# A change to a kernel

A Trainium2 kernel in raw Bass. Each change is traced through the code before it is run; then its result is given, and at the end why.

## The inputs

From the reference program:

~~~python
kernel_name = 'mk_xattn_ffn_d4_seqx_r8_194e41'
~~~

The reference program's inputs, by name, type and shape:

~~~text
x: float32 [64, 128, 128]
ctx_1024: float32 [64, 120, 128]
fside_BxSxS2_0: float32 [64, 128, 120]
mask_Bx1xSxS2_ik1: int32 [64, 1, 128, 120]
mask_BxSxS2_bk1: bool [64, 128, 120]
L0_xattn_Wq: float32 [128, 128]
L0_xattn_bq: float32 [128]
L0_xattn_Wk: float32 [128, 128]
L0_xattn_bk: float32 [128]
L0_xattn_Wv: float32 [128, 128]
L0_xattn_bv: float32 [128]
L0_xattn_Wo: float32 [128, 128]
L0_xattn_bo: float32 [128]
L0_xattn_distance_scaling: float32 []
L0_ffn_weight: float32 [128, 128]
L1_xattn_W_q: float32 [128, 128]
L1_xattn_b_q: float32 [128]
L1_xattn_W_k: float32 [128, 128]
L1_xattn_b_k: float32 [128]
L1_xattn_W_v: float32 [128, 128]
L1_xattn_b_v: float32 [128]
L1_xattn_W_o: float32 [128, 128]
L1_xattn_b_o: float32 [128]
L1_ffn_w1: float32 [512, 128]
L1_ffn_conv_w: float32 [512, 1, 3]
L1_ffn_conv_b: float32 [512]
L1_ffn_w2: float32 [128, 512]
L2_xattn_Wq: float32 [128, 128]
L2_xattn_Wk: float32 [128, 128]
L2_xattn_Wv: float32 [128, 128]
L2_xattn_Wo: float32 [128, 128]
L2_xattn_bo: float32 [128]
L2_ffn_W1: float32 [8, 128, 512]
L2_ffn_b1: float32 [8, 512]
L2_ffn_W2: float32 [8, 512, 128]
L2_ffn_b2: float32 [8, 128]
L3_xattn_Wq: float32 [128, 128]
L3_xattn_bq: float32 [128]
L3_xattn_Wk: float32 [128, 128]
L3_xattn_bk: float32 [128]
L3_xattn_Wv: float32 [128, 128]
L3_xattn_bv: float32 [128]
L3_ffn_ln1_weight: float32 [128]
L3_ffn_ln1_bias: float32 [128]
L3_ffn_ln2_weight: float32 [128]
L3_ffn_ln2_bias: float32 [128]
L3_ffn_qkv_weight: float32 [256, 128]
L3_ffn_proj_weight: float32 [128, 128]
L3_ffn_router_weight: float32 [128, 8]
L3_ffn_moe_w1: float32 [8, 128, 512]
L3_ffn_moe_w2: float32 [8, 512, 128]
~~~

## The kernel

This version passes the check below. Parts that the changes do not touch are left out, as marked.

~~~python
from contextlib import ExitStack
import numpy as np
import concourse.bass as bass
from concourse import mybir
F32 = mybir.dt.float32
BF16 = mybir.dt.bfloat16
F16 = mybir.dt.float16
I32 = mybir.dt.int32
U32 = mybir.dt.uint32
U8 = mybir.dt.uint8
ALU = mybir.AluOpType
ACT = mybir.ActivationFunctionType
AX = mybir.AxisListType
P = 128
NB = 64
NC = 120
NH = 16
DH = P // NH
HG = 4
NG = NH // HG
# ... lines 21 to 29 left out
NIN, NOUT = 4, 4
NQ = 4
QB = NB // NQ
# ... lines 33 to 40 left out
def build(nc, d, out):
    with ExitStack() as ctx:
        def sb(name, shape, dt=F32):
            return ctx.enter_context(nc.sbuf_tensor(name, shape, dt))
# ... lines 45 to 51 left out
        ident, hada, onesf = cpack[:, 0:P], cpack[:, P:2 * P], cpack[:, 2 * P:3 * P]
        groupmask, inmask = cpack[:, 3 * P:3 * P + NG], cpack[:, 3 * P + NG:3 * P + NG + HG]
        descend = cpack[:, 3 * P + NG + HG:3 * P + NG + HG + NE]
        behind = cpack[:, 3 * P + NG + HG + NE:3 * P + NG + HG + NE + 2]
        first_slot = cpack[:, 3 * P + NG + HG + NE + 2:3 * P + NG + HG + 2 * NE + 2]
        expert_no = cpack[:, 3 * P + NG + HG + 2 * NE + 2:3 * P + NG + HG + 3 * NE + 2]
        token_row = cpack[:, 3 * P + NG + HG + 3 * NE + 2:]
        identb = sb("identb", [P, P], BF16)
        causal4 = sb("causal4", [P, 2, 4, P], BF16)
# ... lines 61 to 67 stand in the diff
        rows = sb("rows", [P, 2, P])
        stats = sb("stats", [P, NB, 6])
        rstd = sb("rstd", [P, NB])
        nmr = sb("nmr", [P, NB])
        t1 = sb("t1", [P, NB])
# ... lines 73 to 82 stand in the diff
        vpad = sb("vpad", [P, 2, HG, P])
        negmax = sb("negmax", [P, 2, NH])
        mparts = sb("mparts", [P, 2, P], BF16)
# ... lines 86 to 92 stand in the diff
        workb = ffb[:, 0, :].rearrange("p (a n) -> p a n", a=4)
        qT = ffb[:, 1, :].rearrange("p (a n) -> p a n", a=4)
        ff_flat = ffb[:, :, :].rearrange("p a n -> p (a n)")
        dist4 = ff_flat[:, 0:24 * NC].rearrange("p (b c n) -> p b c n", b=2, c=4)
        mask4_raw = ff_flat[:, 0:16 * NC].bitcast(I32).rearrange("p (b c n) -> p b c n", b=2, c=4)
        mask4_u8 = ff_flat[:, 0:4 * NC].bitcast(U8).rearrange("p (b c n) -> p b c n", b=2, c=4)
        mask4 = ff_flat[:, 16 * NC:24 * NC].rearrange("p (b c n) -> p b c n", b=2, c=4)
# ... lines 100 to 122 left out
        hid = ex[:, :, :].rearrange("p a (c n) -> p a c n", c=FC)
        ra, rb, rc_, rd = (work[:, k, :].rearrange("p (s e) -> p s e", e=NE) for k in range(4))
        selbf = workb[:, 0, :]
        ps = ctx.enter_context(nc.psum_tensor("ps", [P, 8, 512], F32))
# ... lines 127 to 134 stand in the diff
        b_dram = nc.dram_tensor("b_dram", [NB, P, 3 * NC], BF16, kind="Internal").ap()
        slots = nc.dram_tensor("slots", [NE * CAP, ROW], F32, kind="Internal").ap()
        z = nc.dram_tensor("z", [NZ, P], F32, kind="Internal").ap()
# ... lines 138 to 144 stand in the diff
        S = {n: ctx.enter_context(nc.semaphore(n)) for n in names}
        ATT = [0, 1, 2, 3, 4]
        USES = {n: ATT for n in names}
        USES.update({n: [0, 1, 2, 3] for n in ("xn_ready", "xbo_ready", "ctx_in0", "ctx_in1")})
        USES.update({n: [0, 1, 3] for n in ("bias_ready",)})
# ... lines 150 to 155 stand in the diff
        USES.update({n: [10, 11] for n in ("f_mm", "f_q", "f_qT", "f_qTs", "f_out", "f_nrm", "f_o")})
        USES.update({n: [11] for n in ("f_act", "f_scale")})
        def nth(name, s, i, k=1, n=1):
            return (USES[name].index(s) * NB + i) * n + k
        def nth_dma(name, s, t):
            return 16 * (USES[name].index(s) * (NB // 2) + t + 1)
        def bc(ap, n):
            return ap.unsqueeze(1).to_broadcast([ap.shape[0], n, ap.shape[1]])
        def bl(ap, n):
            return ap.unsqueeze(2).to_broadcast([ap.shape[0], ap.shape[1], n])
        def high(ap):
            return ap.bitcast(BF16).rearrange("p (n two) -> p n two", two=2)[:, :, 1]
        def item(I, k):
            t, j = I
            return t + (j + k) // 2, (j + k) % 2
        def num(I):
            return 2 * I[0] + I[1]
        def at(tensor, i):
            if isinstance(i, int):
                return tensor[:, i, :]
            return tensor[:, bass.ds(i, 1), :].rearrange("p a n -> p (a n)")
# ... lines 177 to 198 left out
        def _(sp):
            sp.dma_start(cpack[:], d["cpack"]).then_inc(S["consts_in"], 16)
            sp.dma_start(h_all[:, 32:42, :], d["bpack"]).then_inc(S["consts_in"], 16)
            sp.dma_start(h_all[:, 42:42 + HG, :], d["selpack"]).then_inc(S["consts_in"], 16)
# ... lines 203 to 214 left out
            sp.dma_start(ex[0:3, 1, 0:FF], d["convb"].to_broadcast([3, FF])).then_inc(S["weights_in"], 16)
            sp.dma_start(b1c[:], d["b1c"]).then_inc(S["weights_in"], 16)
            sp.dma_start(b2c[:], d["b2c"]).then_inc(S["weights_in"], 16)
            for c in range(4):
                part = slice(c * NB // 4, (c + 1) * NB // 4)
                sp.dma_start(logs[:, part, :], d["dist"][part].rearrange("b q k -> q b k")
                             ).then_inc(S[f"dist_in{c}"], 16)
            sp.dma_start(w1_sb[:], d["L2_W1"].rearrange("e p f -> p e f")).then_inc(S["moe_w_in"], 16)
            for e in range(NE):
                sp.dma_start(w2_sb[:, e, :, :],
                             d["L2_W2"][e].rearrange("(c p) n -> p c n", p=P)).then_inc(S["moe_w_in"], 16)
# ... lines 226 to 232 stand in the diff
                    for r in range(4):
                        sp.dma_start(raw[32 * r:32 * r + 32, j, :, :],
                                     src[bass.ds(num(I), 1)].rearrange("a (c i) k -> i (a c) k", c=4)
                                     ).then_inc(S[f"bias_in{j}"], 16)
                if s == 4:
                    for c in range(2):
                        sp.dma_start(xn[c * NB:(c + 1) * NB, j, :],
                                     u_dram[:, bass.ds(2 * num(I) + c, 1), :].rearrange("s a n -> s (a n)")
                                     ).then_inc(S[f"u_in{j}"], 16)
            def attention(s):
                if s:
                    sp.wait_ge(S["stage_go"], GO[s])
                sp.dma_start(wm[:], d["wm"][s].rearrange("m p n -> p m n")).then_inc(S["stage_w_in"], 16)
                sp.dma_start(rows[:], d["rows"][s].unsqueeze(0).to_broadcast([P, 2, P])).then_inc(S["stage_w_in"], 16)
# ... lines 247 to 250 left out
                def bias_out(I):
                    t, j = I
                    sp.wait_ge(S["bias3_ready"], nth("bias3_ready", s, num(I)))
                    sp.sem_inc(S["sp_step"], 1)
                    sp.dma_start(b_dram[bass.ds(num(I), 1)].rearrange("a q n -> (a q) n"),
                                 bparts[:, j, :, :].rearrange("p m n -> p (m n)")).then_inc(S[f"b_out{j}"], 16)
                def bias_back(I, used):
                    t, j = I
                    if used:
                        sp.wait_ge(S["b_ready"], nth("b_ready", s, num(I) - 2))
                        sp.sem_inc(S["sp_step"], 1)
                    sp.wait_ge(S[f"b_out{j}"], nth_dma("b_out0", s, t))
                    for r in range(4):
                        sp.dma_start(dist4[32 * r:32 * r + 32, j, :, :],
                                     b_dram[bass.ds(num(I), 1)].rearrange("a (c i) n -> i (a c) n", c=4)
                                     ).then_inc(S[f"b4_in{j}"], 16)
                if s == 0:
                    bias_out((0, 0))
                    bias_out((0, 1))
                    bias_back((0, 0), False)
                    bias_out((1, 0))
# ... lines 272 to 278 stand in the diff
                    sp.sem_inc(S["sp_step"], 1)
                    att_loads(s, item(I, 2))
                reload((0, 0))
                def body(I, has):
                    if has(3):
                        reload(item(I, 1))
# ... lines 285 to 291 left out
                def store_y(I):
                    sp.wait_ge(S["x_done"], nth("x_done", s, num(I)))
                    sp.sem_inc(S["sp_step"], 1)
# ... lines 295 to 313 left out
            sp.dma_start(rows[:], d["rows"][5].unsqueeze(0).to_broadcast([P, 2, P])).then_inc(S["stage_w_in"], 16)
# ... lines 315 to 319 left out
            for j in range(2):
                sp.wait_ge(S[f"y_out{j}"], 2 * nth_dma("y_out0", 4, NB // 2 - 1))
            sp.dma_start(rows[:], d["rows"][6].unsqueeze(0).to_broadcast([P, 2, P])).then_inc(S["stage_w_in"], 16)
# ... lines 323 to 346 left out
        def _(pe):
# ... lines 348 to 351 left out
            def attention(s):
                nk = nkeys(s)
                def bias4(j, part=0):
# ... lines 355 to 358 left out
                    return causal4[:, 0 if s == 2 else 1, :, 0:nk]
                def turn(I, first=False):
                    t, j = I
                    i = num(I)
                    if not first:
                        pe.wait_ge(S["q_ready"], nth("q_ready", s, i - 1))
# ... lines 365 to 383 stand in the diff
                    t, j = I
                    pe.matmul(v_ps[0:nk, :], kv_src(j), wm[:, 2, :], start=True, stop=True
                              ).then_inc(S["vproj_ready"], 1)
                def scores_by_query(I, first, half):
                    t, j = I
                    i = num(I)
                    if half == 0:
                        pe.wait_ge(S["q_ready"], nth("q_ready", s, i))
                        pe.wait_ge(S["k_ready"], nth("k_ready", s, i))
                        if s in (1, 3):
                            pe.wait_ge(S["bias_ready"], nth("bias_ready", s, i))
                        if s == 0:
                            pe.wait_ge(S[f"b4_in{j}"], 4 * nth_dma("b4_in0", s, t))
                    if half or not first:
                        pe.wait_ge(S["max_ready"], nth("max_ready", s, i, 2 * half, NG))
                    pe.sem_inc(S["pe_step"], 1)
                    for m in range(4):
                        for c in range(2):
                            of = slice((2 * half + c) * 32, (2 * half + c) * 32 + 32)
                            pe.matmul(a_ps[c][32 * m:32 * m + 32, 0:HG * nk], identb[of, of], bc(bias4(j)[of, m, :], HG),
                                      start=True, stop=False, skip_group_check=True)
                    for c in range(2):
                        g = 2 * half + c
                        of = slice(g * 32, g * 32 + 32)
                        pe.matmul(a_ps[c][:, 0:HG * nk], high(qs[of, j, :]), high(kblk[of, j, 0:HG * nk]),
                                  start=False, stop=True, skip_group_check=True).then_inc(S["a_ready"], 1)
                def turn_max(I):
                    t, j = I
                    pe.wait_ge(S["mparts_ready"], nth("mparts_ready", s, num(I), 2, 2))
                    pe.transpose(mT_ps, mparts[:, j, :], identb[:]).then_inc(S["mT_out"], 1)
                def bank(g):
                    return b_ps[g // 2][0:nk, (g % 2) * 512:(g % 2) * 512 + 512]
                def scores_by_key(I, first):
                    t, j = I
                    i = num(I)
                    if not first:
                        pe.wait_ge(S["e_ready"], nth("e_ready", s, i - 1, 2, 2))
                    parts = 3 if s == 0 else 1
                    for part in range(parts):
                        for m in range(4):
                            for g in range(NG):
                                of = slice(g * 32, g * 32 + 32)
# ... lines 426 to 432 stand in the diff
                            pe.matmul(bank(g)[:, k * P:(k + 1) * P], kblk[of, j, k * nk:(k + 1) * nk], qs[of, j, :],
                                      start=False, stop=False, skip_group_check=True)
                def less_max(I):
                    t, j = I
                    pe.wait_ge(S["mT_ready"], nth("mT_ready", s, num(I)))
                    for k in range(HG):
                        for g in range(NG):
                            of = slice(g * 32, g * 32 + 32)
# ... lines 441 to 505 stand in the diff
            def wait4(name, s, t, j, back_by=0):
                pe.wait_ge(S[name], nth(name, s, 4 * t + j - back_by))
            def hadamard_ffn():
                def four(name, I, k=3):
                    pe.wait_ge(S[name], nth(name, 10, 4 * num(I) + k))
                def turn(I, used):
                    if used:
                        four("f_xT", item(I, -1))
                    for k in range(4):
                        four("f_nrm", I, k)
                        pe.transpose(ps[:, 0, k * P:(k + 1) * P], nrm4[:, I[1], k, :], ident).then_inc(S["f_T"], 1)
# ... lines 517 to 549 left out
            def conv_ffn():
                def turn(I, used):
                    for k in range(2):
                        pair("f_xn", I, k)
                        if used and not k:
                            pair("f_xT", item(I, -1))
                        pe.transpose(ps[:, 6, k * P:(k + 1) * P], xn[:, 2 * I[1] + k, :], ident
                                     ).then_inc(S["f_T"], 1)
                def conv(I, used):
                    for k in range(2):
# ... lines 560 to 564 left out
                        for tap in range(3):
                            mm = pe.matmul(ps[:, j, :], xqT[:, j, tap:tap + P], wconv[:, tap, :],
                                           start=False, stop=tap == 2)
                        mm.then_inc(S["f_mm"], 1)
                def turn_hidden(I, used):
                    for k in range(2):
# ... lines 571 to 573 left out
                        for c in range(FC):
                            mm = pe.transpose(ps[:, 4, 256 * k + 64 * c:256 * k + 64 * c + 64].bitcast(BF16),
                                              workb[:, 2 * I[1] + k, c * P:(c + 1) * P], identb[:])
                        mm.then_inc(S["f_qT"], 1)
                def down(I, used):
                    for k in range(2):
# ... lines 580 to 582 left out
                        for c in range(FC):
                            mm = pe.matmul(ps[:, 5, k * P:(k + 1) * P], qT[:, 2 * I[1] + k, c * P:(c + 1) * P],
                                           w2q[:, c, :], start=c == 0, stop=c == FC - 1)
                        mm.then_inc(S["f_out"], 1)
# ... lines 587 to 597 left out
            def expert_ffn():
                def turn(t, bank):
                    for j in range(4):
                        wait4("f_xn", 12, t, j)
                        if bank is None:
                            wait4("f_xT", 12, t, j, 4)
                        elif not j:
                            wait4("f_xT", 12, t, 3, 4)
                        o = ps[:, j, 0:P] if bank is None else ps[:, bank, j * P:(j + 1) * P]
                        pe.transpose(o, xn[:, j, :], ident).then_inc(S["f_T"], 1)
# ... lines 608 to 626 left out
                def down(u):
# ... lines 628 to 630 left out
                    for c in range(FC):
                        pe.wait_ge(S["f_gelu"], u * FC + c + 1)
                        mm = pe.matmul(ps[:, 4 + u % 2, :], w2_sb[:, e, c, :], hid[:, u % 2, c, :],
                                       start=c == 0, stop=c == FC - 1)
                    mm.then_inc(S["f_down"], 1)
# ... lines 636 to 648 left out
            def moe():
                for c in range(NQ):
                    logits(c)
                    of = ps[:, 4 + c % 2, :]
# ... lines 653 to 658 left out
                def turn(g):
                    pe.wait_ge(S[f"slot_in{g % NIN}"], 16 * (g // NIN + 1))
                    if g >= 2:
                        pe.wait_ge(S["m_xg"], g - 1)
                    for j in range(4):
                        mm = pe.transpose(ps[:, 6 + g % 2, j * P:(j + 1) * P], slot_in[:, g % NIN, j, 0:P], ident)
                    mm.then_inc(S["m_T"], 1)
# ... lines 666 to 672 left out
                def down(g):
# ... lines 674 to 677 left out
                    for r in range(4):
                        for c in range(FC):
                            mm = pe.matmul(ps[:, 4 + g % 2, r * P:(r + 1) * P], hid[:, g % 2, c, r * P:(r + 1) * P],
                                           w2_sb[:, e, c, :], start=c == 0, stop=c == FC - 1)
                    mm.then_inc(S["f_down"], 1)
# ... lines 683 to 691 left out
            def logits(c):
                if c >= 2:
                    pe.wait_ge(S["routed"], c - 1)
                for t in range(c * QB // 4, (c + 1) * QB // 4):
                    for j in range(4):
                        wait4("f_xn", 13, t, j)
                        wait4("f_xT", 13, t, j, 4)
                        pe.transpose(ps[:, j, 0:P], at(xT_all, 4 * t + j), ident).then_inc(S["f_T"], 1)
# ... lines 700 to 714 left out
        def _(act):
# ... lines 716 to 718 left out
            def attention(s):
                nk = nkeys(s)
# ... lines 721 to 728 stand in the diff
                    act.activation(qs[:, j, :], front[:, 0:P], ACT.Identity, bias=qbias[:, s:s + 1],
                                   scale=QSCALE[s]).then_inc(S["q_ready"], 1)
                def copy_max(I):
# ... lines 732 to 737 stand in the diff
                    act.activation(ex[0:nk, j, c * 1024:(c + 1) * 1024], b_ps[c][0:nk, :], ACT.Exp
                                   ).then_inc(S["e_ready"], 1)
                def norm_in(I, wait=True):
# ... lines 741 to 743 left out
                    if wait:
                        act.wait_ge(S["T_ready"], nth("T_ready", s, num(I) - 2))
                    act.activation(xn[:, j, :], at(x, num(I)), ACT.Identity, bias=col(nmr, num(I)),
                                   scale=col(rstd, num(I))).then_inc(S["xn_ready"], 1)
                def body(I, has):
                    if has(1):
# ... lines 750 to 759 stand in the diff
                norm_in((0, 0), False)
                norm_in((0, 1), False)
# ... lines 762 to 766 left out
            def turned(s, dst):
                def f(t):
                    for j in range(4):
                        act.wait_ge(S["f_T"], nth("f_T", s, 4 * t + j))
                        act.copy(dst(t, j), ps[:, j, 0:P]).then_inc(S["f_xT"], 1)
                return f
            def hadamard_ffn():
                def four(name, I, k=3):
                    act.wait_ge(S[name], nth(name, 10, 4 * num(I) + k))
                def body(I, has):
# ... lines 777 to 784 left out
                    if has(2):
                        far = item(I, 2)
# ... lines 787 to 789 left out
                        for k in range(4):
                            act.copy(nT4[:, far[1], k, :], ps[:, 0, k * P:(k + 1) * P]).then_inc(S["f_xT"], 1)
# ... lines 792 to 800 left out
            def conv_ffn():
# ... lines 802 to 810 left out
                def body(I, has):
                    if has(3):
                        norm(item(I, 3), has(1))
                    if has(1):
                        nxt = item(I, 1)
# ... lines 816 to 828 left out
                    if has(2):
                        far = item(I, 2)
# ... lines 831 to 838 left out
            def expert_ffn():
                act.wait_ge(S["stage_go"], GO[12])
                act.wait_ge(S["cleared"], 32)
                copy = turned(12, lambda t, j: at(xT_all, 4 * t + j))
                with act.Fori(0, NB // 8) as t:
                    copy(t)
                for u in range(2 * NE):
# ... lines 846 to 851 left out
                    if u < NE:
                        t = NB // 8 + u
                        act.wait_ge(S["f_T"], nth("f_T", 12, 4 * t + 3))
                        for j in range(4):
                            act.copy(at(xT_all, 4 * t + j), ps[:, 6, j * P:(j + 1) * P]).then_inc(S["f_xT"], 1)
            def hidden_in():
                def norm(dst, src, done):
                    with act.Fori(0, NB // 8) as t:
                        for j in range(8):
                            i = 8 * t + j
                            act.activation(at(dst, i), at(src, i), ACT.Identity, bias=col(nmr, i),
                                           scale=col(rstd, i)).then_inc(S[done], 1)
# ... lines 864 to 868 left out
            def moe():
                copy = turned(13, lambda t, j: work[:, j, 0:P])
# ... lines 871 to 877 left out
                for c in range(NQ):
# ... lines 879 to 882 left out
                    first, last = c * QB // 4, (c + 1) * QB // 4
# ... lines 884 to 924 left out
        def _(dve):
            chain = [0]
            def link(ins):
                chain[0] += 1
                ins.then_inc(S["dve_step"], 1)
                dve.wait_ge(S["dve_step"], chain[0])
            class Loop:
# ... lines 932 to 934 left out
                def turn(self, t):
                    self.t, self.k = t, 0
# ... lines 937 to 975 left out
            dve.tensor_copy(causal4[:].rearrange("p a c n -> p (a c) n"), h_all[:, 32:40, :])
            dve.tensor_copy(trib[:], h_all[:, 40, :])
# ... lines 978 to 987 stand in the diff
            link(dve.scalar_tensor_tensor(dscale[:], dscale[:], -1.0, dscale[:], ALU.mult, ALU.min))
            for c in range(2):
# ... lines 990 to 1021 left out
            def attention(s):
                nk = nkeys(s)
                def keys(I):
                    t, j = I
                    dve.wait_ge(S["proj_ready"], nth("proj_ready", s, num(I)))
                    dve.wait_ge(S["q_ready"], nth("q_ready", s, num(I)))
                    dve.scalar_tensor_tensor(
                        kblk[:, j, 0:HG * nk].rearrange("p (a n) -> p a n", a=HG), bc(front[:, P:P + nk], HG),
                        cols[:, 2 * s + 1:2 * s + 2], bl(inmask, nk), ALU.add, ALU.mult
                    ).then_inc(S["k_ready"], 1)
# ... lines 1032 to 1042 stand in the diff
                    i = num(I)
                    for g in groups:
                        dve.wait_ge(S["a_ready"], nth("a_ready", s, i, g + 1, NG))
                        dve.tensor_reduce(negmax[:, j, HG * g:HG * g + HG],
                                          a_ps[g % 2][:, 0:HG * nk].rearrange("p (a n) -> p a n", a=HG),
                                          AX.X, ALU.max, negate=True).then_inc(S["max_ready"], 1)
                def max_parts(I):
                    t, j = I
                    i = num(I)
                    dve.wait_ge(S["max_ready"], nth("max_ready", s, i, NG, NG))
# ... lines 1053 to 1055 left out
                    if s == 3:
                        dve.tensor_scalar(hi, whole, -MASKED / 2, None, ALU.min).then_inc(S["mparts_ready"], 1)
                        dve.wait_ge(S["mparts_ready"], nth("mparts_ready", s, i, 1, 2))
                        dve.scalar_tensor_tensor(low, whole, -MASKED / 2, hi, ALU.min, ALU.subtract
                                                 ).then_inc(S["mparts_ready"], 1)
                    else:
                        dve.tensor_copy(hi, whole).then_inc(S["mparts_ready"], 1)
                        dve.wait_ge(S["mparts_ready"], nth("mparts_ready", s, i, 1, 2))
                        dve.tensor_tensor(low, whole, hi, ALU.subtract).then_inc(S["mparts_ready"], 1)
# ... lines 1065 to 1091 stand in the diff
                    i = num(I)
                    if s < 4:
                        dve.wait_ge(S["x_done"], nth("x_done", s, i))
# ... lines 1095 to 1106 stand in the diff
                        if s == 4 and has(-4):
# ... lines 1108 to 1119 stand in the diff
                if s < 4:
                    chain[0] += NB
                    dve.wait_ge(S["dve_step"], chain[0])
# ... lines 1123 to 1180 left out
            def conv_ffn():
# ... lines 1182 to 1211 left out
                def add_out(I):
                    j = 2 * I[1]
                    for k in range(2):
# ... lines 1215 to 1217 left out
                        dve.scalar_tensor_tensor(at(x, i), ps[:, 5, k * P:(k + 1) * P], sc[:, j + k, 3:4],
                                                 at(x, i), ALU.mult, ALU.add).then_inc(S["f_o"], 1)
# ... lines 1220 to 1232 left out
            def expert_ffn():
                def norm(t):
                    for j in range(4):
                        dve.wait_ge(S["f_T"], nth("f_T", 12, 4 * t + j - 4))
                        normalise(xn[:, j, :], 4 * t + j).then_inc(S["f_xn"], 1)
                L = Loop(NB // 4, 8)
                def add_back(t):
# ... lines 1240 to 1245 left out
                    dve.sem_inc(S["f_back"], 4)
# ... lines 1247 to 1285 left out
            def moe():
# ... lines 1287 to 1391 left out
                for g in range(NGR):
# ... lines 1393 to 1396 left out
                    dve.tensor_tensor(y_out[:, g % NOUT, :, :], ps[:, 4 + g % 2, :].rearrange("p (a n) -> p a n", a=4),
                                      bl(pick_c[:, g % NOUT, 1, :], P), ALU.mult).then_inc(S["m_y"], 1)
# ... lines 1399 to 1427 left out
        def _(pool):
            def settled():
                pool.sem_inc(S["pool_step"], 1)
            def attention(s):
                nk = nkeys(s)
                def bias(I, used):
# ... lines 1434 to 1437 left out
                    if s == 0:
                        if used:
                            pool.wait_ge(S[f"b_out{j}"], nth_dma("b_out0", s, t - 1))
                        pool.wait_ge(S["bln_ready"], nth("bln_ready", s, i))
                        settled()
                        pool.tensor_tensor(biasf[:, j, :], at(logs, i), dscale[:, 0:1].to_broadcast([P, NC]), ALU.mult
                                           ).then_inc(S["biasf_ready"], 1)
                        pool.wait_ge(S["biasf_ready"], nth("biasf_ready", s, i))
                        settled()
                        pool.tensor_copy(bparts[:, j, 0, :], biasf[:, j, :]).then_inc(S["bias_ready"], 1)
                        pool.wait_ge(S["bias_ready"], nth("bias_ready", s, i))
                        pool.tensor_tensor(biasf[:, j, :], biasf[:, j, :], bparts[:, j, 0, :], ALU.subtract
                                           ).then_inc(S["bleft_ready"], 1)
                        pool.wait_ge(S["bleft_ready"], nth("bleft_ready", s, i))
                        settled()
                        pool.tensor_copy(bparts[:, j, 1, :], biasf[:, j, :]).then_inc(S["bias2_ready"], 1)
                        pool.wait_ge(S["bias2_ready"], nth("bias2_ready", s, i))
                        pool.tensor_tensor(bparts[:, j, 2, :], biasf[:, j, :], bparts[:, j, 1, :], ALU.subtract
                                           ).then_inc(S["bias3_ready"], 1)
                        return
                    if used:
                        pool.wait_ge(S["b_ready"], nth("b_ready", s, i - 2))
                    pool.wait_ge(S[f"bias_in{j}"], 4 * nth_dma("bias_in0", s, t))
                    raw = mask4_raw if s == 1 else mask4_u8
                    settled()
                    pool.tensor_scalar(mask4[:, j, :, :].rearrange("p c n -> p (c n)"),
                                       raw[:, j, :, :].rearrange("p c n -> p (c n)"), 0.0, MASKED, ALU.is_equal, ALU.mult
                                       ).then_inc(S["bias_ready"], 1)
                def add_bo(I):
                    i = num(I)
                    if s < 3:
                        pool.wait_ge(S["xn_ready"], nth("xn_ready", s, i))
                        pool.tensor_tensor(at(x, i), at(x, i), rows[:, 1, :], ALU.add).then_inc(S["xbo_ready"], 1)
# ... lines 1471 to 1483 left out
            def expert_back():
                for half in range(2):
                    pool.wait_ge(S["f_acc"], NE * (half + 1))
                    with pool.Fori(half * NB // 8, (half + 1) * NB // 8) as t:
                        for j in range(4):
                            pool.wait_ge(S["f_back"], 4 * t + j + 1)
                            settled()
                            pool.tensor_copy(work[:, j, 0:P], at(h_all, 4 * t + j)).then_inc(S["f_cp"], 1)
# ... lines 1492 to 1515 left out
            pool.sem_inc(S["f_back"], 4)
# ... lines 1517 to 1522 left out
            pool.sem_inc(S["ffn2_done"], 1)
# ... lines 1524 to 1527 left out
def kernel(**inputs):
# ... lines 1529 to 1557 left out
    moe_q, moe_k, moe_v = qkv[r + (h % 2) * DH + e], qkv[r + 2 * DH + e], qkv[r + 3 * DH + e]
    z = np.zeros((P, P), f)
    wm = np.stack([np.stack([w.T for w in ws]) for ws in (
        [a["L0_xattn_W" + c] for c in "qkvo"],
        [a["L1_xattn_W_" + c] for c in "qkvo"],
        [a["L2_xattn_W" + c] for c in "qkvo"],
# ... lines 1564 to 1577 stand in the diff
        "L0_w": a["L0_ffn_weight"], "w1T": a["L1_ffn_w1"].T,
        "w2T": a["L1_ffn_w2"].T.reshape(FC, P, P).transpose(1, 0, 2),
# ... lines 1580 to 1592 left out
~~~

## The check

Each version is built for the chip and then run in the instruction-level simulator with its race detector on. The run must end, and the outputs must be finite and agree with the reference within bounds. A version can fail by a data race, a semaphore race, a deadlock, NaN or inf, wrong values, a read of memory that it has not written, or a refusal by the build. The simulator fills memory that was never written with NaN and refuses most reads of bytes that still belong to an earlier tile.

## Change 1, to the kernel above

~~~diff
--- before.py
+++ after.py
@@ -61,7 +61,6 @@
         trib = sb("trib", [P, P], BF16)
         onesb = sb("onesb", [P, P], BF16)
         selb = sb("selb", [P, HG, P], BF16)
-        onesp = sb("onesp", [P, HG, HG * DH])
         wm = sb("wm", [P, 4, P])
         cols = sb("cols", [P, 10])
         qbias = sb("qbias", [P, 5])
@@ -73,10 +72,10 @@
         t2 = sb("t2", [P, NB])
         dscale = sb("dscale", [P, 1])
         xn = sb("xn", [P, 4, P])
-        ctx_sb = sb("ctx_sb", [NC, 2, P])
+        ctxT = sb("ctxT", [P, 2, NC])
         biasf = sb("biasf", [P, 2, NC])
         bparts = sb("bparts", [P, 2, 3, NC], BF16)
-        xcT = sb("xcT", [P, 2, 2 * P])
+        xcT = sb("xcT", [P, 2, P])
         qk = sb("qk", [P, 4, FF])
         qs = qk[:, 0:2, 0:P]
         kblk = qk[:, 2:4, :]
@@ -86,7 +85,9 @@
         mT = sb("mT", [P, 2, P], BF16)
         ex = sb("ex", [P, 2, NH * P])
         ffb = sb("ffb", [P, 2, NH * P], BF16)
-        rec = sb("rec", [P, 2, P])
+        rec = sb("rec", [P, 2, NH])
+        pv_sb = qk[:, 0:2, P:3 * P]
+        o_sb = qk[:, 0:2, 3 * P:4 * P]
         oT = sb("oT", [P, 2, P])
         y_sb = sb("y_sb", [P, 2, P])
         work = qk[:, :, :]
@@ -127,8 +128,9 @@
         a_ps = [ps[:, 0, :], ps[:, 1, :]]
         b_ps = [ps[:, 2:4, :].rearrange("p a n -> p (a n)"), ps[:, 4:6, :].rearrange("p a n -> p (a n)")]
         front, back = ps[:, 6, :], ps[:, 7, :]
-        mT_ps = ps[:, 0, 0:64].bitcast(BF16)
-        num_ps, den_ps, v_ps = (back[:, k * P:(k + 1) * P] for k in range(3))
+        mT_ps = ps[:, 7, P:P + 64].bitcast(BF16)
+        v_ps = front[:, 2 * P:3 * P]
+        pv_ps, oT_ps, tr_ps = back[:, 0:2 * P], back[:, 0:P], back[:, 2 * P:4 * P]
         o_ps = front[:, 3 * P:4 * P]
         u_dram = nc.dram_tensor("u_dram", [NB, P, P], F32, kind="Internal").ap()
         y_dram = nc.dram_tensor("y_dram", [NB, P, P], F32, kind="Internal").ap()
@@ -138,7 +140,7 @@
         names = """consts_in weights_in stage_w_in u_out ctx_in0 ctx_in1 bias_in0 bias_in1 pe_step b_out0 b_out1 b4_in0 b4_in1 u_in0 u_in1
             y_out0 y_out1 y_in0 y_in1 y_in2 y_in3 moe_w_in out_done stage_go sq_in sq_out dve_step setup_dve setup_pe
             xn_ready T_ready xcT_ready proj_ready vproj_ready vpad_ready q_ready k_ready bln_ready
-            biasf_ready bias_ready bleft_ready bias2_ready bias3_ready a_ready max_ready mparts_ready mT_out mT_ready b_ready e_ready pv_ready rec_ready eps_ready
+            biasf_ready bias_ready bleft_ready bias2_ready bias3_ready a_ready max_ready mparts_ready mT_out mT_ready b_ready e_ready pv_ready pvs_ready tr_ready oT_out oT_ready rec_ready eps_ready
             o_ready wo_ready xbo_ready x_done
             f_nrm f_o f_scale q0_step scaled qx_step qh_step f_xn f_T f_xT f_mm f_q f_qT f_qTs f_out f_act f_up f_gelu f_down f_acc f_cp f_back f_backT
             f_lg f_copied h_ready un_ready hn_ready hn_scaled u_made y_added x_added x_in0 x_in1 dist_in0 dist_in1 dist_in2 dist_in3 blank_ready cleared dealt slot_in0 slot_in1 slot_in2 slot_in3 z_out0 z_out1 z_out2 z_out3 z_in0 z_in1 z_in2 z_in3 m_T m_xg m_pick m_y routed x_final h_scaled tiny_ready pool_step route_dve route_pe route_act ffn2_done sp_step""".split()
@@ -150,6 +152,7 @@
         USES.update({n: [1, 3] for n in ("bias_in0", "bias_in1")})
         USES.update({n: [0] for n in ("bln_ready", "biasf_ready", "bleft_ready", "bias2_ready", "bias3_ready", "b_out0", "b4_in0")})
         USES.update({n: [3] for n in ("eps_ready",)})
+        USES.update({n: [0, 1, 2, 4] for n in ("oT_out", "oT_ready", "wo_ready")})
         USES.update({n: [4] for n in ("u_in0", "u_in1", "y_out0", "y_out1")})
         USES.update({n: [10, 11, 12, 13] for n in ("f_T", "f_xT")})
         USES.update({n: [11, 12, 13] for n in ("f_xn",)})
@@ -226,7 +229,7 @@
             def att_loads(s, I):
                 t, j = I
                 if s < 4:
-                    sp.dma_start(ctx_sb[:, j, :], d["ctx"][bass.ds(num(I), 1)].rearrange("a k n -> (a k) n")
+                    sp.dma_start(ctxT[:, j, :], d["ctxT"][bass.ds(num(I), 1)].rearrange("a n k -> (a n) k")
                                  ).then_inc(S[f"ctx_in{j}"], 16)
                 if s in (1, 3):
                     raw, src = (mask4_raw, d["mask1"]) if s == 1 else (mask4_u8, d["mask3"])
@@ -272,7 +275,10 @@
                     bias_back((0, 1), False)
                 def reload(I):
                     i = num(I)
-                    sp.wait_ge(S["T_ready"], nth("T_ready", s, i))
+                    if s == 4:
+                        sp.wait_ge(S["T_ready"], nth("T_ready", s, i))
+                    else:
+                        sp.wait_ge(S["vproj_ready"], nth("vproj_ready", s, i))
                     sp.sem_inc(S["sp_step"], 1)
                     if s in (1, 3):
                         sp.wait_ge(S["bias_ready"], nth("bias_ready", s, i))
@@ -365,19 +371,17 @@
                         pe.wait_ge(S["k_ready"], nth("k_ready", s, i - 1))
                     if s < 4:
                         pe.wait_ge(S["xn_ready"], nth("xn_ready", s, i))
-                        pe.wait_ge(S[f"ctx_in{j}"], nth_dma("ctx_in0", s, t))
                     else:
                         pe.wait_ge(S[f"u_in{j}"], 2 * nth_dma("u_in0", s, t))
-                    mm = pe.transpose(front[:, 0:P], xn[:, j, :], ident)
-                    if s < 4:
-                        mm = pe.transpose(front[:, P:P + NC], ctx_sb[:, j, :], ident[0:NC, 0:NC])
-                    mm.then_inc(S["T_ready"], 1)
+                    pe.transpose(front[:, 0:P], xn[:, j, :], ident).then_inc(S["T_ready"], 1)
                 def kv_src(j):
-                    return xcT[:, j, 0:P] if s == 4 else xcT[:, j, P:P + NC]
+                    return xcT[:, j, :] if s == 4 else ctxT[:, j, :]
                 def project(I):
                     t, j = I
                     pe.wait_ge(S["xcT_ready"], nth("xcT_ready", s, num(I)))
                     pe.matmul(front[:, 0:P], wm[:, 0, :], xcT[:, j, 0:P], start=True, stop=True)
+                    if s < 4:
+                        pe.wait_ge(S[f"ctx_in{j}"], nth_dma("ctx_in0", s, t))
                     pe.matmul(front[:, P:P + nk], wm[:, 1, :], kv_src(j), start=True, stop=True
                               ).then_inc(S["proj_ready"], 1)
                 def project_v(I):
@@ -426,7 +430,6 @@
                                 mine = bank(g).rearrange("p (a n) -> p a n", a=HG)[:, :, 32 * m:32 * m + 32]
                                 pe.matmul(mine, bias4(j, part)[of, m, :], bc(identb[of, of], HG),
                                           start=part == 0 and m == 0, stop=False, skip_group_check=True)
-                    turn_max(I)
                     for k in range(HG):
                         for g in range(NG):
                             of = slice(g * 32, g * 32 + 32)
@@ -441,65 +444,78 @@
                             mm = pe.matmul(bank(g)[:, k * P:(k + 1) * P], selb[of, k, 0:nk], mT[of, j, :],
                                            start=False, stop=True, skip_group_check=True)
                     mm.then_inc(S["b_ready"], 1)
-                def numerators(I):
+                def values(I):
                     t, j = I
                     pe.wait_ge(S["vpad_ready"], nth("vpad_ready", s, num(I)))
                     pe.wait_ge(S["e_ready"], nth("e_ready", s, num(I), 2, 2))
-                    for k in range(HG):
-                        for g in range(NG):
-                            of = slice(g * 32, g * 32 + 32)
-                            h = g * HG + k
-                            pe.matmul(num_ps[of, :], vpad[0:nk, j, k, of], ex[0:nk, j, h * P:(h + 1) * P],
-                                      start=k == 0, stop=k == HG - 1, skip_group_check=True)
-                def denominators(I):
-                    t, j = I
-                    for k in range(HG):
-                        for g in range(NG):
-                            of = slice(g * 32, g * 32 + 32)
-                            h = g * HG + k
-                            mm = pe.matmul(den_ps[of, :], onesp[0:nk, k, :], ex[0:nk, j, h * P:(h + 1) * P],
-                                           start=False, stop=k == HG - 1, skip_group_check=True)
+                    for b in range(2):
+                        for k in range(2):
+                            for g in range(NG):
+                                of = slice(g * 32, g * 32 + 32)
+                                h = g * HG + 2 * b + k
+                                mm = pe.matmul(pv_ps[of, b * P:(b + 1) * P], vpad[0:nk, j, 2 * k + b, of],
+                                               ex[0:nk, j, h * P:(h + 1) * P], start=b == 0 and k == 0, stop=k == 1,
+                                               skip_group_check=True)
                     mm.then_inc(S["pv_ready"], 1)
+                def by_row(I):
+                    t, j = I
+                    pe.wait_ge(S["pvs_ready"], nth("pvs_ready", s, num(I)))
+                    for b in range(2):
+                        mm = pe.transpose(tr_ps[:, b * P:(b + 1) * P], pv_sb[:, j, b * P:(b + 1) * P], ident)
+                    mm.then_inc(S["tr_ready"], 1)
+                def turn_out(I):
+                    t, j = I
+                    pe.transpose(oT_ps, o_sb[:, j, :], ident).then_inc(S["oT_out"], 1)
                 def project_out(I):
                     t, j = I
-                    pe.wait_ge(S["o_ready"], nth("o_ready", s, num(I)))
-                    if s == 3:
-                        mm = pe.transpose(o_ps, oT[:, j, :], ident)
-                    else:
-                        mm = pe.matmul(o_ps, oT[:, j, :], wm[:, 3, :], start=True, stop=True)
-                    mm.then_inc(S["wo_ready"], 1)
+                    pe.wait_ge(S["oT_ready"], nth("oT_ready", s, num(I)))
+                    pe.matmul(o_ps, oT[:, j, :], wm[:, 3, :], start=True, stop=True).then_inc(S["wo_ready"], 1)
                 def body(I, has):
                     now, done, last, nxt, far = I, item(I, -2), item(I, -1), item(I, 1), item(I, 2)
                     if has(0):
                         scores_by_key(now, not has(-1))
-                        less_max(now)
+                    if has(-2):
+                        pe.wait_ge(S["o_ready"], nth("o_ready", s, num(done)))
+                        if s != 3:
+                            turn_out(done)
+                    if has(0):
+                        turn_max(now)
                     if has(1):
                         scores_by_query(nxt, False, 0)
-                    if has(-2):
+                    if has(0):
+                        less_max(now)
+                    if has(-2) and s != 3:
                         project_out(done)
-                    if has(2):
-                        turn(far)
                     if has(0):
                         pe.wait_ge(S["vpad_ready"], nth("vpad_ready", s, num(now)))
                     if has(1):
                         project_v(nxt)
+                    if has(2):
+                        turn(far)
                     if has(-1):
-                        numerators(last)
+                        if has(-2) and s != 3:
+                            pe.wait_ge(S["oT_ready"], nth("oT_ready", s, num(done)))
+                        values(last)
                     if has(1):
                         scores_by_query(nxt, False, 1)
+                    if has(2):
+                        if has(-2) and s != 3:
+                            pe.wait_ge(S["x_done"], nth("x_done", s, num(done)))
+                        pe.wait_ge(S["vpad_ready"], nth("vpad_ready", s, num(nxt)))
+                        project(far)
                     if has(-1):
-                        denominators(last)
-                    if has(2):
-                        if has(-2):
-                            pe.wait_ge(S["x_done"], nth("x_done", s, num(done)))
-                        project(far)
+                        by_row(last)
                 pe.wait_ge(S["stage_go"], GO[s])
                 pe.wait_ge(S["stage_w_in"], W_IN[s])
                 turn((0, 0), True)
+                pe.wait_ge(S["xcT_ready"], nth("xcT_ready", s, 0))
+                if s < 4:
+                    pe.wait_ge(S["ctx_in0"], nth_dma("ctx_in0", s, 0))
+                project_v((0, 0))
                 project((0, 0))
-                project_v((0, 0))
                 scores_by_query((0, 0), True, 0)
                 scores_by_query((0, 0), True, 1)
+                pe.wait_ge(S["vpad_ready"], nth("vpad_ready", s, 0))
                 turn((0, 1))
                 project((0, 1))
                 steps(pe, body)
@@ -721,8 +737,7 @@
                 def copy_turned(I):
                     t, j = I
                     act.wait_ge(S["T_ready"], nth("T_ready", s, num(I)))
-                    w = P if s == 4 else P + NC
-                    act.copy(xcT[:, j, 0:w], front[:, 0:w]).then_inc(S["xcT_ready"], 1)
+                    act.copy(xcT[:, j, :], front[:, 0:P]).then_inc(S["xcT_ready"], 1)
                 def scale_q(I):
                     t, j = I
                     act.wait_ge(S["proj_ready"], nth("proj_ready", s, num(I)))
@@ -732,6 +747,14 @@
                     t, j = I
                     act.wait_ge(S["mT_out"], nth("mT_out", s, num(I)))
                     act.copy(mT[:, j, :], mT_ps).then_inc(S["mT_ready"], 1)
+                def copy_out(I):
+                    t, j = I
+                    act.wait_ge(S["oT_out"], nth("oT_out", s, num(I)))
+                    act.copy(oT[:, j, :], oT_ps).then_inc(S["oT_ready"], 1)
+                def copy_values(I):
+                    t, j = I
+                    act.wait_ge(S["pv_ready"], nth("pv_ready", s, num(I)))
+                    act.copy(pv_sb[:, j, :], pv_ps).then_inc(S["pvs_ready"], 1)
                 def exps(I, c):
                     t, j = I
                     act.wait_ge(S["b_ready"], nth("b_ready", s, num(I)))
@@ -750,10 +773,16 @@
                         scale_q(item(I, 1))
                     if has(0):
                         copy_max(I)
+                    if has(-2) and s != 3:
+                        copy_out(item(I, -2))
+                    if has(0):
                         exps(I, 0)
-                        exps(I, 1)
                     if has(2):
                         copy_turned(item(I, 2))
+                    if has(0):
+                        exps(I, 1)
+                    if has(-1):
+                        copy_values(item(I, -1))
                     if has(3):
                         norm_in(item(I, 3))
                 act.wait_ge(S["stage_go"], GO[s])
@@ -978,10 +1007,10 @@
             dve.tensor_copy(onesb[:], h_all[:, 41, :])
             dve.tensor_copy(selb[:], h_all[:, 42:42 + HG, :])
             dve.memset(mparts[:], 0.0)
-            link(dve.memset(onesp[:], 0.0))
-            for k in range(HG):
-                dve.memset(onesp[:, k, k * DH:(k + 1) * DH], 1.0)
-            dve.memset(vpad[:], 0.0)
+            link(dve.memset(vpad[:], 0.0))
+            for k in range(2):
+                dve.memset(vpad[:, :, 2 * k:2 * k + 2, :].rearrange("p j b (c n) -> p j (b c) n", n=HG * DH)
+                           [:, :, :, 16 * k + DH:16 * k + DH + 1], 1.0)
             dve.memset(xqT[:], 0.0)
             for s in range(5):
                 dve.tensor_scalar(qbias[:, s:s + 1], cols[:, 2 * s:2 * s + 1], QSCALE[s], None, ALU.mult)
@@ -1032,11 +1061,10 @@
                 def values_in(I):
                     t, j = I
                     dve.wait_ge(S["vproj_ready"], nth("vproj_ready", s, num(I)))
-                    by_head = "p (c k e) -> p k c e", {"c": NG, "k": HG}
                     own = vpad[0:nk, j, :, :].rearrange("p k n -> p (k n)")
-                    own = bass.AP(own.tensor, own.offset, [own.ap[0], [P + DH, HG], [HG * DH, NG], [1, DH]])
-                    dve.tensor_tensor(own, v_ps[0:nk, :].rearrange(by_head[0], **by_head[1]),
-                                      rows[0:nk, 0, :].rearrange(by_head[0], **by_head[1]), ALU.add
+                    own = bass.AP(own.tensor, own.offset, [own.ap[0], [2 * P + 2 * DH, 2], [HG * DH, 2 * NG], [1, DH]])
+                    dve.tensor_tensor(own, v_ps[0:nk, :].rearrange("p (k m e) -> p k m e", k=2, e=DH),
+                                      rows[0:nk, 0, :].rearrange("p (k m e) -> p k m e", k=2, e=DH), ALU.add
                                       ).then_inc(S["vpad_ready"], 1)
                 def maxima(I, groups):
                     t, j = I
@@ -1065,27 +1093,33 @@
                 def divide(I):
                     t, j = I
                     i = num(I)
-                    dve.wait_ge(S["pv_ready"], nth("pv_ready", s, i))
-                    den = den_ps
+                    dve.wait_ge(S["tr_ready"], nth("tr_ready", s, i))
+                    by_head = tr_ps.rearrange("p (h e) -> p h e", e=2 * DH)
+                    den = by_head[:, :, DH]
                     if s == 3:
-                        dve.tensor_scalar(rec[:, j, :], den_ps, 1e-6, None, ALU.add).then_inc(S["eps_ready"], 1)
+                        dve.tensor_scalar(rec[:, j, :], den, 1e-6, None, ALU.add).then_inc(S["eps_ready"], 1)
                         dve.wait_ge(S["eps_ready"], nth("eps_ready", s, i))
                         den = rec[:, j, :]
                     dve.reciprocal(rec[:, j, :], den).then_inc(S["rec_ready"], 1)
                     dve.wait_ge(S["rec_ready"], nth("rec_ready", s, i))
-                    dve.tensor_tensor(oT[:, j, :], num_ps, rec[:, j, :], ALU.mult).then_inc(S["o_ready"], 1)
+                    dve.tensor_tensor(o_sb[:, j, :].rearrange("p (h e) -> p h e", e=DH), by_head[:, :, 0:DH],
+                                      bl(rec[:, j, :], DH), ALU.mult).then_inc(S["o_ready"], 1)
                 def add_out(I, has):
                     t, j = I
                     i = num(I)
+                    if s == 3:
+                        dve.wait_ge(S["o_ready"], nth("o_ready", s, i))
+                        dve.tensor_tensor(at(x, i), o_sb[:, j, :], at(x, i), ALU.add).then_inc(S["x_done"], 1)
+                        return
                     if has(2):
                         dve.wait_ge(S["xcT_ready"], nth("xcT_ready", s, i + 4))
-                    if s < 4:
-                        dve.wait_ge(S["wo_ready"], nth("wo_ready", s, i))
-                        if s < 3:
-                            dve.wait_ge(S["xbo_ready"], nth("xbo_ready", s, i))
+                    elif has(1):
+                        dve.wait_ge(S["vproj_ready"], nth("vproj_ready", s, i + 3))
+                    dve.wait_ge(S["wo_ready"], nth("wo_ready", s, i))
+                    if s < 3:
+                        dve.wait_ge(S["xbo_ready"], nth("xbo_ready", s, i))
                         ins = dve.tensor_tensor(at(x, i), o_ps, at(x, i), ALU.add)
                     else:
-                        dve.wait_ge(S["wo_ready"], nth("wo_ready", s, i))
                         ins = dve.tensor_copy(y_sb[:, j, :], o_ps)
                     ins.then_inc(S["x_done"], 1)
                 def new_stats(I):
@@ -1095,12 +1129,10 @@
                         bn(i).then_inc(S["dve_step"], 1)
                 def body(I, has):
                     done, nxt = item(I, -2), item(I, 1)
+                    if has(-2):
+                        divide(done)
                     if has(1):
                         keys(nxt)
-                    if has(-2):
-                        divide(done)
-                    if has(0):
-                        values_in(I)
                     if has(1):
                         maxima(nxt, (0, 1))
                     if has(-2):
@@ -1108,12 +1140,19 @@
                             dve.wait_ge(S[f"y_out{done[1]}"], 2 * nth_dma("y_out0", 4, done[0] - 1))
                         add_out(done, has)
                     if has(1):
+                        if has(2):
+                            dve.wait_ge(S["xcT_ready"], nth("xcT_ready", s, num(I) + 2))
+                        if has(-1):
+                            dve.wait_ge(S["pv_ready"], nth("pv_ready", s, num(I) - 1))
+                        values_in(nxt)
+                    if has(-2):
+                        new_stats(done)
+                    if has(1):
                         maxima(nxt, (2, 3))
                         max_parts(nxt)
-                    if has(-2):
-                        new_stats(done)
                 dve.wait_ge(S["stage_w_in"], W_IN[s])
                 keys((0, 0))
+                values_in((0, 0))
                 maxima((0, 0), range(NG))
                 max_parts((0, 0))
                 steps(dve, body)
@@ -1564,14 +1603,21 @@
         [a["L3_xattn_W" + c] for c in "qkv"] + [z],
         [moe_q, moe_k, moe_v, a["L3_ffn_proj_weight"]])])
     zr = np.zeros(P, f)
+    pos = np.arange(P)
+    slot, lane = pos // DH, pos % DH
+    by_slot = (slot % HG // 2 * 8 + slot // HG * 2 + slot % 2) * DH + lane
+    by_value = (slot // NG % 2 * 8 + slot % NG * 2 + slot // 8) * DH + lane
+    wm[:, 0:2] = wm[:, 0:2][:, :, :, by_slot]
+    wm[:, 2] = wm[:, 2][:, :, by_value]
     cols = np.stack([a["L0_xattn_bq"], a["L0_xattn_bk"], a["L1_xattn_b_q"], a["L1_xattn_b_k"], zr, zr,
-                     a["L3_xattn_bq"], a["L3_xattn_bk"], zr, zr], axis=1)
+                     a["L3_xattn_bq"], a["L3_xattn_bk"], zr, zr], axis=1)[by_slot]
     rows = np.stack([np.stack(v) for v in (
         [a["L0_xattn_bv"], a["L0_xattn_bo"]], [a["L1_xattn_b_v"], a["L1_xattn_b_o"]],
         [zr, a["L2_xattn_bo"]], [a["L3_xattn_bv"], zr], [zr, zr],
         [a["L3_ffn_ln1_weight"], a["L3_ffn_ln1_bias"]], [a["L3_ffn_ln2_weight"], a["L3_ffn_ln2_bias"]])])
+    rows[0:5, 0] = rows[0:5, 0][:, by_value]
     arrays = {
-        "x": a["x"], "ctx": a["ctx_1024"], "dist": a["fside_BxSxS2_0"],
+        "x": a["x"], "ctxT": a["ctx_1024"].transpose(0, 2, 1), "dist": a["fside_BxSxS2_0"],
         "mask1": a["mask_Bx1xSxS2_ik1"].reshape(NB, P, NC), "mask3": a["mask_BxSxS2_bk1"],
         "cpack": cpack, "bpack": bpack, "selpack": selpack, "wm": wm, "cols": cols, "rows": rows,
         "dscale": a["L0_xattn_distance_scaling"].reshape(1, 1), "router": a["L3_ffn_router_weight"],
~~~

### Trace

1. The hunks in order.
 - Drops `onesp`. Replaces `ctx_sb` with `ctxT` [P,2,NC] and shrinks `xcT` to [P,2,P].
 - Shrinks `rec` to [P,2,NH]. Puts `pv_sb` at qk rows 0:2, columns P:3P, and `o_sb` at 3P:4P.
 - PSUM: `v_ps` moves to bank 6, 2P:3P. Bank 7 takes `pv_ps`/`oT_ps` from 0, `mT_ps` from P, `tr_ps` from 2P.
 - New semaphores `pvs_ready tr_ready oT_out oT_ready`. `oT_out`, `oT_ready` and `wo_ready` are used in stages 0, 1, 2, 4.
 - SP: loads `ctxT`; `reload` waits on `vproj_ready` for s<4.
 - PE: no context transpose; `values`, `by_row`, `turn_out`; new body and prologue orders.
 - ACT: `copy_out`, `copy_values`.
 - DVE: ones columns in `vpad`, new `values_in`, `divide`, `add_out`, new body order.
 - Host: permutes Wq, Wk, Wv, the biases, and transposes ctx.

2. Does `pv_sb` or `o_sb` overlap another live tile? FC=4 with P=128 gives FF=512. `qs` is columns 0:128, `pv_sb` 128:384, `o_sb` 384:512, and `kblk` is rows 2:4. They are disjoint. Space only shrinks.

3. Head order. Slot h = 4g+2b+k gets original head 8b+2g+k through `by_slot`. `values` puts slot h at partitions 32g+16k, columns bP. After `by_row` it lands at 128b+32g+16k, which is `by_head` index 8b+2g+k, the original order, so Wo needs no permutation. `values_in` reads position k*64+m*8+e with m=4b+g and writes offset k*(256+16)+32m+e, i.e. vpad slot 2k+b. `by_value` for slot 8k+4b+g gives 8b+2g+k. It matches. `rows[0:5, 0]` and `cols` take the same permutations.

4. Denominators. `memset(... 16 * k + DH ...)` writes 1.0 at column 16k+8 of every 32-column group in slots 2k and 2k+1. The values occupy 16k..16k+7, so `by_head[:, :, DH]` is the sum. The unused columns are zero from `link(dve.memset(vpad[:], 0.0))`, one link as before. Each [32-partition, P] output is fully written, so `copy_values` reads no unwritten byte.

5. Accumulation bits. `start=b == 0 and k == 0` clears bank 7 in each quadrant once; b=1,k=0 then finds clear bits in P:2P and overwrites, and k=1 adds. The Trainium skill's PSUM page gives exactly this rule for `first_mm` per bank × quadrant. No other group is open in bank 7 then.

6. Bank 7 collisions, middle trip i=10. PE writes oT(8) after `o_ready`(8), then mT(10). ACT reads mT(10), then oT(8). `values`(9) comes after `oT_ready`(8), or for s=3 after the `mT_ready` wait in `less_max`(10). ACT copies it; `by_row`(9) waits `pvs_ready`(9). DVE reads `tr_ps`(9) on trip 11, and PE's next bank 7 write is behind `o_ready`(9). On trip 1 no `tr_ps` has been written before `turn_max`. Closed.

7. Bank 6 collisions, i=10. `project_out`(8), `project_v`(11) and `turn`(12) follow `q_ready`(11) and `k_ready`(11). ACT reads turn(12). DVE reads `o_ps` and `v_ps` only after `xcT_ready`(12). `project`(12) waits `x_done`(8) and `vpad_ready`(11). For s=3 `add_out` touches no PSUM, and `values_in` still waits xcT. On trip 62 `add_out` waits `vproj_ready`(63), since `has(2)` is false. On 63 and 64 `project_out` is behind an `o_ready` that DVE issues after its older reads. Closed.

8. Could the new waits form a cycle? On trip 10, PE's `x_done`(8) needs xcT(12), which needs T(12) and `b_ready`(10), both issued earlier by PE. `vpad_ready`(11) needs `pv_ready`(9) from `values`(9), also earlier. `max_ready` groups 0,1 precede `values_in` on DVE. No cycle.

9. Is `ctxT` overwritten too early in steady state? SP on trip i calls `reload(item(I, 1))`, waits `vproj_ready`(i+1), then loads item i+3 into the same slot. PE ran `project`(i+1) on trip i-1, before `project_v`(i+1) on trip i. MATMULs complete in program order, so both reads are finished. Closed for these trips.

10. The same question for the prologue, where the order differs. PE runs
 `project_v((0, 0))` then `project((0, 0))`.
 The first reads `ctxT[:, 0, :]` through `kv_src(j)` and raises `vproj_ready` to its item-0 value. The second then runs the Q matmul and
 `pe.matmul(front[:, P:P + nk], wm[:, 1, :], kv_src(j), ...)`,
 which reads `ctxT[:, 0, :]` again.
 SP calls `reload((0, 0))`: `sp.wait_ge(S["vproj_ready"], nth("vproj_ready", s, i))` with i=0, then `att_loads(s, item(I, 2))`. Item 2 is (1,0), slot j=0, so the DMA writes `ctxT[:, 0, :]`. The released event precedes the K matmul, and the K matmul has no wait that holds back SP.

11. Does another wait order the pair? `sp.sem_inc(S["sp_step"], 1)` waits for nothing. In stages 1 and 3 the extra `bias_ready`(0) comes from Pool, whose bias work for item 0 depends on a mask DMA. In stage 0 SP waits on `bias3_ready`, whose source of `bln_ready` is left out, so that stage may be ordered. In stage 2 the printed `reload` has only the `vproj_ready` wait. Not on `proj_ready`, nor anything after the K matmul. PE's `wait_ge(S["ctx_in0"], ...)` in `project` is already met by the first load and orders nothing against the second. The pair is a DMA write against a PE read of the same SBUF bytes, unordered.

12. Would values go wrong? The Trainium skill's DMA page puts HWDGE first byte near 0.6 µs, while two small matmuls follow V at once, so the values likely survive. A checker of ordering still objects. The earlier wait on `T_ready` covered the sole context read, the transpose; this change adds a second read after the signal.

13. Weighing. Layout, permutation, accumulation bits, banks 6 and 7 and the wait graph all close. What remains is the prologue of an s<4 attention stage: the reload of `ctxT` slot 0 released by `vproj_ready`(0) while the K projection of item 0 still has to read it. It is unordered on every schedule in stage 2 by the printed lines. The forecast is a data race on `ctxT`, with the remaining chance resting on a detector that needs actual overlap in time.

Verdict before the run: it fails with a data race (chance of passing: 17 in 100).

### Result

The version failed with a data race.

~~~text
RaceCondition: Single-core race (core 0)
WRITE(ctxT) without proper synchronization with prior op READ(ctxT) which is PE instruction #7, but this WRITE is only synchronized with PE instructions through #5. The current op is SDMA packets on HWDGE queue of SP (qSPDynamicHW) engines 0,1,2,3,4,5,6,7,8,9,10,11,12,13,14,15 (#44 on engine 0).
Prior Instruction I-1173 :  PE Matmult wait:S[ctx_in0]>=16 out=[dt.float32@ps_set+3200:[[4096, 128], [1, 120]]] in=[dt.float32@ctxT_set:[[240, 128], [1, 120]], dt.float32@wm_set+128:[[512, 128], [1, 128]]] start_tensor_calc=True stop_tensor_calc=True tile_size=(128, 128) tile_position=(0, 0)  update:S[proj_ready]++1
Current Instruction I-108 :  SP DMACopy out=[dt.float32@ctxT_set:[[240, 128], [1, 120]]] in=[dt.float32@in_ctxT_set+30720:[[120, 128], [1, 120]]] queue=qSPDynamicHW mode=Copy oob_is_err=True cce_op=AluOpType.bypass single_packet=False ant_dge_precooked=True  update:S[ctx_in0]+=16
~~~

## Trying a fix

Step 10 found it: PE instruction #7 is the K matmul reading `ctxT`, and the wait on `vproj_ready` covers PE only through #5. The threshold `ctx_in0` 16 places it in stage 0. SP must also wait for `proj_ready`, leaving PE's bank 6 order untouched.

~~~diff
--- before.py
+++ after.py
@@ -280,4 +280,5 @@
                     else:
                         sp.wait_ge(S["vproj_ready"], nth("vproj_ready", s, i))
+                        sp.wait_ge(S["proj_ready"], nth("proj_ready", s, i))
                     sp.sem_inc(S["sp_step"], 1)
                     if s in (1, 3):
~~~

`proj_ready` is raised by the K matmul, so with both waits the reload follows both reads of `ctxT` in the prologue and in the loop. In the loop `project` precedes `project_v`, so no cycle arises; in the prologue `project((0, 0))` needs only loads already issued. Later increments come from PE in order and are safe for the wait. The main risk is a second fault, since the run stopped in stage 0 before the loops and later stages were exercised. Chance of passing: 77 in 100.

The patched version passed the check.

The run bears out the cause and shows no second fault in later stages; the patched version was not run on a chip. The patch cures the race: SP waits for both readers. In the loop the wait adds no order; in the prologue the load waits for two more matmuls, Q and K. Delaying `project_v((0, 0))` past `project((0, 0))`, `q_ready` and `k_ready` might also serve, untested. The forecast's "needs only loads already issued" is inexact: `project` also waits on `xcT_ready`.

## Why change 1 failed

A DMA that overwrites a buffer has to be ordered behind every earlier read of it; the message reports one pair that breaks this rule. Before the change the context transpose was the only reader of `ctx_sb`, and it raised `T_ready`. The increment of `proj_ready` sits on the key matmul, and the Trainium skill's PSUM page says such updates fire on completion. On a chip the overlap is possible; by step 12's estimate from the first-byte time it is unlikely, and no chip run tests it.

The trace in hindsight. Step 10 decided it, and step 9 holds for the steady state, where `project` comes a trip before `project_v`. Step 11 left stage 0 open because the source of `bln_ready` is left out. The message settles it: the read waits on `ctx_in0` at 16, which `nth_dma("ctx_in0", s, 0)` gives for stage 0 alone (528 for stage 1). The doubt in step 13, that the detector might need overlap in time, is answered by a message that reports missing ordering. The patched version passed, which agrees with steps 6 to 8 on the banks and the wait graph.

To carry over. When a staging copy is removed and several matmuls read a DMA-loaded buffer directly, check that the waits releasing the next load cover every read of the buffer in every issue order, the prologue as well as the loop. One signal from the last reader does this where the readers complete in order; so do separate waits for each reader.
